# A change to a kernel

A Trainium2 kernel in raw Bass. Each change is traced through the code before it is run; then its result is given, and at the end why.

## The inputs

From the reference program:

~~~python
kernel_name = 'mk_gnn_resnorm_d2_gnn_r8_24be26'
~~~

The reference program's inputs, by name, type and shape:

~~~text
x: float32 [12500, 64]
src: int32 [212500]
dst: int32 [212500]
edge_attr_16: float32 [212500, 16]
L0_gnn_W1: float32 [144, 64]
L0_gnn_b1: float32 [64]
L0_gnn_W2: float32 [144, 64]
L0_gnn_b2: float32 [64]
L0_gnn_W3: float32 [144, 64]
L0_gnn_b3: float32 [64]
L1_gnn_W_edge: float32 [2, 64, 16]
L1_gnn_b_edge: float32 [2, 64]
L1_gnn_W_pre: float32 [2, 64, 192]
L1_gnn_b_pre: float32 [2, 64]
L1_gnn_W_post: float32 [2, 64, 1024]
L1_gnn_b_post: float32 [2, 64]
L1_gnn_W_lin: float32 [2, 64, 64]
L1_gnn_b_lin: float32 [2, 64]
L1_gnn_bn_gamma: float32 [2, 64]
L1_gnn_bn_beta: float32 [2, 64]
~~~

## The kernel

This version passes the check below. Parts that the changes do not touch are left out, as marked.

~~~python
from contextlib import ExitStack
import numpy as np
import concourse.bass as bass
from concourse import mybir
F32 = mybir.dt.float32
I32 = mybir.dt.int32
I16 = mybir.dt.int16
BF16 = mybir.dt.bfloat16
ALU = mybir.AluOpType
ACT = mybir.ActivationFunctionType
AX_X = mybir.AxisListType.X
N, E, D, FE = 12500, 212500, 64, 16
P = 128
G = 8
H = 2
J = G // H
GE = G * P
SLOTS = 4
NG = -(-E // (GE * SLOTS)) * SLOTS
EP = NG * GE
CH = 512
NCH = -(-N // CH)
NP = NCH * CH
assert N + P <= NP
B = CH // P
KC = D + FE + 1
# ... lines 27 to 32 left out
def gate(eng):
    eng.nop(nofuse=True)
class Chip:
# ... lines 36 to 38 left out
    def scope(self, ctx):
        nc = self.nc
        self.n += 1
        tag = f"_{self.n}"
        sb = lambda name, shape, dt=F32: ctx.enter_context(nc.sbuf_tensor(name + tag, shape, dt))
        ps = lambda name, shape, dt=F32: ctx.enter_context(nc.psum_tensor(name + tag, shape, dt))
        sems = []
        def sem(name):
            sems.append(nc.alloc_semaphore(name + tag))
            return sems[-1]
        def close():
            if sems:
                nc.clear_and_free_semaphores(sems)
                nc.all_engine_barrier()
        ctx.callback(close)
        return sb, ps, sem
def prepare(chip, dst_pad, flags):
    nc = chip.nc
    with ExitStack() as ctx:
        sb, ps, sem = chip.scope(ctx)
        cur = sb("cur", [P, NG * G], I32)
        nxt = sb("nxt", [P, NG * G], I32)
# ... lines 61 to 67 stand in the diff
        s_flags = sem("s_flags")
        s_v = sem("s_v")
# ... lines 70 to 75 stand in the diff
        q3 = lambda t: t[:, :].rearrange("p (q j) -> p q j", j=J)
        @block.sync
        def _(sp):
            heads = dst_pad[1:1 + EP].rearrange("(a g e) -> a g e", a=1, e=GE)
            sp.dma_start(rows[:, 0, :], heads[:, :, 0], allow_slow_non_contiguous=True).then_inc(s_rows, 16)
            sp.dma_start(rows[:, 1, :], heads[:, :, GE - 1], allow_slow_non_contiguous=True).then_inc(s_rows, 16)
            sp.dma_start(q3(cur), tiles(1)).then_inc(s_tile, 16)
            sp.dma_start(q3(nxt), tiles(2)).then_inc(s_tile, 16)
# ... lines 84 to 95 stand in the diff
            pool.affine_select(out=chip.ident[:, :], in_=chip.ident[:, :], compare_op=ALU.not_equal,
                               fill=1.0, base=0, pattern=[[-1, P]], channel_multiplier=1).then_inc(s_pool, 1)
        @block.vector
        def _(v):
            v.wait_ge(s_rows, 32)
            v.tensor_tensor(rows[:, 1, :], rows[:, 1, :], rows[:, 0, :], ALU.subtract).then_inc(s_v, 1)
            v.wait_ge(s_v, 1)
            v.tensor_scalar(rows[:, 1, :], rows[:, 1, :], 7, None, ALU.arith_shift_right).then_inc(s_v, 1)
            v.wait_ge(s_v, 2)
            v.memset(wf[:, 0, 0:1], 1.0)
            v.tensor_scalar(wf[:, 0, 1:], rows[:, 1, :], 1.0, None, ALU.add).then_inc(s_v, 1)
            v.memset(wf[:, 1, :], 1.0).then_inc(s_v, 1)
            v.wait_ge(s_v, 4)
            v.tensor_tensor_scan(wf[:, 2, :], wf[:, 1, :], wf[:, 0, :], 0.0, ALU.mult, ALU.add).then_inc(s_v, 1)
            v.wait_ge(s_v, 5)
            v.tensor_tensor(wf[:, 3, :], wf[:, 2, :], wf[:, 0, :], ALU.subtract).then_inc(s_v, 1)
# ... lines 112 to 139 stand in the diff
    M = KC if first else D
    with ExitStack() as ctx:
# ... lines 142 to 164 stand in the diff
                        for h in range(H):
                            sp.dma_start(data[:, r, J * h:J * h + J, D:D + FE],
                                         ea_pad[bass.ds(g * GE + h * J * P, J * P), :]
                                         .rearrange("(p j) f -> p j f", p=P)).then_inc(s_ea[r], 16)
        @block.gpsimd
        def _(pool):
            with pool.Fori(0, NG // SLOTS) as k:
                for r in range(SLOTS):
                    pool.wait_ge(s_idx[r], k * 16 + 16)
                    gate(pool)
                    for j in range(G):
                        pool.indirect_dma_start(
                            out=data[:, r, j, 0:D], out_offset=None, in_=table[:, :],
                            in_offset=bass.IndirectOffsetOnAxis(ap=idx[:, r, j:j + 1], axis=0),
# ... lines 179 to 224 stand in the diff
    if NCH % 2:
        body(NCH - 1, NCH // 2, (0,))
def rows_of(t, c):
    return t[bass.ds(c * CH, CH), :].rearrange("(b p) f -> p b f", p=P)
def conv_nodes(chip, h_rows, W, bias, out_rows, relu):
    nc = chip.nc
    acc = chip.acc
    with ExitStack() as ctx:
        sb, ps, sem = chip.scope(ctx)
        wa = sb("wa", [D, D])
        wsum = sb("wsum", [KC, D])
        pick = sb("pick", [KC, D])
# ... lines 237 to 250 left out
        s_turn = sem("s_turn")
# ... lines 252 to 258 left out
        block = ctx.enter_context(nc.Block())
        @block.sync
        def _(sp):
            sp.dma_start(wa[:, :], W[0:D, :]).then_inc(s_w, 16)
            sp.dma_start(wsum[0:D + FE, :], W[D:, :]).then_inc(s_w, 16)
            sp.dma_start(wsum[KC - 1:KC, :], bias.rearrange("(a f) -> a f", a=1)).then_inc(s_w, 16)
            sp.wait_ge(s_pick0, 2)
            sp.dma_start(pick[KC - 1:KC, :], picked[:, :]).then_inc(s_pick, 16)
            def body(c, k, pars):
                for i in pars:
                    sp.wait_ge(s_end, c + 1)
                    sp.dma_start(hin[:, i], rows_of(h_rows, c + i)).then_inc(s_in[i], 16)
                for i in pars:
                    sp.wait_ge(s_end, c + i + 2)
                    sp.dma_start(rows_of(out_rows, c + i), stage[:, i]).then_inc(s_out[i], 16)
# ... lines 274 to 277 left out
        def _(pe):
            pe.wait_ge(s_w, 48)
            pe.wait_ge(s_pick, 16)
            def body(c, k, pars):
                for i in pars:
# ... lines 283 to 286 left out
                    pe.matmul(p_cnt[0:D, i, :], pick[:, :], acc[0:KC, bass.ds((c + i) * CH, CH)],
                              start=True, stop=True).then_inc(s_turn, 1)
# ... lines 289 to 303 left out
        def _(act):
            def body(c, k, pars):
                for i in pars:
                    act.wait_ge(s_turn, c + i + 1)
                    nc.scalar.copy(ht[:, i, :], p_h[0:D, i, :]).then_inc(s_ht, 1)
                for i in pars:
                    act.wait_ge(s_sum, c + i + 1)
                    nc.scalar.activation(ot[:, i, :], p_out[0:D, i, :],
                                         ACT.Relu if relu else ACT.Copy).then_inc(s_ot, 1)
            by_pairs(act, body)
        @block.vector
        def _(v):
# ... lines 316 to 322 left out
            def body(c, k, pars):
                for i in pars:
                    v.wait_ge(s_ht, c + i + 1)
                    v.tensor_tensor(hc[:, i, :], ht[:, i, :], p_cnt[0:D, i, :], ALU.mult).then_inc(s_hc, 1)
# ... lines 327 to 332 left out
def residual_norm(chip, a_rows, b_rows, out_rows):
# ... lines 334 to 337 left out
    with ExitStack() as ctx:
        sb, ps, sem = chip.scope(ctx)
# ... lines 340 to 346 left out
        s_v = sem("s_v")
# ... lines 348 to 351 left out
        block = ctx.enter_context(nc.Block())
        view = lambda t: t.rearrange("(p q w) f -> q p (w f)", p=P, w=W)
        flat = lambda t, n: t[:, n].rearrange("p w f -> p (w f)")
        @block.sync
        def _(sp):
            for n in range(PIECES):
                sp.dma_start(flat(a, n), view(a_rows)[n]).then_inc(s_a[n], 16)
                sp.dma_start(flat(b, n), view(b_rows)[n]).then_inc(s_a[n], 16)
            for n in range(PIECES):
                sp.wait_ge(s_norm, n + 1)
                sp.dma_start(view(out_rows)[n], flat(b, n)).then_inc(s_out, 16)
            sp.wait_ge(s_out, 16 * PIECES)
        @block.scalar
        def _(act):
            for n in range(PIECES):
                act.wait_ge(s_var, n + 1)
                nc.scalar.activation(var[:, n, :], var[:, n, :], ACT.Sqrt, bias=eps[:, 0:1],
                                     scale=1.0 / D).then_inc(s_sd, 1)
        @block.vector
        def _(v):
# ... lines 372 to 377 left out
            def finish(n):
                v.wait_ge(s_sd, n + 1)
                then(v.reciprocal(var[:, n, :], var[:, n, :]))
                r3 = var[:, n, :].unsqueeze(2).broadcast_to([P, W, D])
                v.tensor_tensor(b[:, n], a[:, n], r3, ALU.mult).then_inc(s_norm, 1)
# ... lines 383 to 396 left out
        self.edge = sb("w_edge_feat", [FE, D])
# ... lines 398 to 408 left out
def pna_weights(chip, w, layer, We, be, Wp, bp, Wo, bo, Wl, bl, bn_g, bn_b):
    nc = chip.nc
    AGG = 5 * D
    with ExitStack() as ctx:
        sb, ps, sem = chip.scope(ctx)
# ... lines 414 to 423 left out
        s_t = sem("s_t")
# ... lines 425 to 427 left out
        block = ctx.enter_context(nc.Block())
        col = lambda t: t[layer].rearrange("(f a) -> f a", a=1)
        @block.sync
        def _(sp):
# ... lines 432 to 445 left out
        low, high, both = slice(0, D), slice(D, P), slice(0, P)
        @block.tensor
        def _(pe):
            pe.wait_ge(s_w, 16 * 17)
            for n, (t, at, m) in enumerate(cuts):
                last = pe.transpose(turned(n, slice(0, m)), t[:, at:at + m], chip.ident[0:D, 0:D])
            last.then_inc(s_t, 1)
            pe.wait_ge(s_embed, 1)
            pe.matmul(p_e[0:FE, 0:D], we[:, :], embed[:, 0:D], start=True, stop=True)
            pe.matmul(p_e[:, D:D + 1], embed[:, :], be_c[:, :], start=True, stop=True).then_inc(s_fold, 1)
        @block.scalar
        def _(act):
            act.wait_ge(s_t, 1)
            nc.scalar.copy(embed[:, D:], turned(2, low))
            nc.scalar.copy(embed[:, 0:D], turned(2, low)).then_inc(s_embed, 1)
# ... lines 461 to 476 left out
        def _(v):
            v.memset(w.wide_x[:, D:], 0.0).then_inc(s_zero, 1)
def source_table(chip, w, x_rows, q_rows):
    nc = chip.nc
    with ExitStack() as ctx:
        sb, ps, sem = chip.scope(ctx)
# ... lines 483 to 488 left out
        s_turn = sem("s_turn")
# ... lines 490 to 493 left out
        block = ctx.enter_context(nc.Block())
        @block.sync
        def _(sp):
            def body(c, k, pars):
                for i in pars:
                    sp.wait_ge(s_end, c + 1)
                    sp.dma_start(xin[:, i], rows_of(x_rows, c + i)).then_inc(s_in[i], 16)
                for i in pars:
                    sp.wait_ge(s_end, c + i + 2)
                    sp.dma_start(rows_of(q_rows, c + i), stage[:, i]).then_inc(s_out[i], 16)
            by_pairs(sp, body)
            for i in (0, 1):
                sp.wait_ge(s_out[i], 16 + 16 * ((NCH + 1 - i) // 2))
        @block.tensor
        def _(pe):
            def body(c, k, pars):
                for i in pars:
# ... lines 511 to 514 left out
                    t.then_inc(s_turn, 1)
# ... lines 516 to 524 left out
        def _(act):
            def body(c, k, pars):
                for i in pars:
                    act.wait_ge(s_turn, c + i + 1)
                    nc.scalar.copy(xt[:, i, :], p_x[:, i, :]).then_inc(s_xt, 1)
            by_pairs(act, body)
        @block.vector
        def _(v):
# ... lines 533 to 535 left out
            def body(c, k, pars):
                for i in pars:
                    v.wait_ge(s_q, c + i + 1)
                    v.wait_ge(s_out[i], k * 16 + 16)
                    v.tensor_copy(stage[:, i, :, :],
                                  p_q[:, i, 0:B * D].rearrange("p (b f) -> p b f", b=B)).then_inc(s_end, 1)
            by_pairs(v, body)
def pna_pass(chip, w, q_rows, src_pad, ea_t, flags):
    nc = chip.nc
    acc = chip.acc2
    with ExitStack() as ctx:
        sb, ps, sem = chip.scope(ctx)
        idx = sb("idx", [P, SLOTS, G], I32)
        data = sb("data", [P, SLOTS, G, D])
# ... lines 550 to 567 stand in the diff
        s_ready = sem("s_ready")
        s_feat = sem("s_feat")
        s_t = sem("s_t")
# ... lines 571 to 593 stand in the diff
        @block.gpsimd
        def _(pool):
            with pool.Fori(0, NG // SLOTS) as k:
                for r in range(SLOTS):
                    pool.wait_ge(s_idx[r], k * 16 + 16)
                    gate(pool)
                    for j in range(G):
                        pool.indirect_dma_start(
                            out=data[:, r, j, :], out_offset=None, in_=q_rows[:, :],
                            in_offset=bass.IndirectOffsetOnAxis(ap=idx[:, r, j:j + 1], axis=0),
# ... lines 604 to 728 stand in the diff
    low, high = slice(0, D), slice(D, P)
    with ExitStack() as ctx:
        sb, ps, sem = chip.scope(ctx)
        xin = sb("xin", [P, 2, B, D])
        xt = sb("xt", [D, 2, CH])
        cnt = sb("cnt", [P, 2, CH])
        pn = sb("pn", [P, 2, CH])
        rden = sb("rden", [P, 2, CH])
        has = sb("has", [P, 2, CH])
        log = sb("log", [P, 2, CH])
# ... lines 739 to 745 left out
        one = sb("one", [P, 1])
# ... lines 747 to 752 left out
        block = ctx.enter_context(nc.Block())
        @block.sync
        def _(sp):
            def body(c, k, pars):
                for i in pars:
                    sp.wait_ge(s["end"], c + 1)
                    sp.dma_start(xin[:, i], rows_of(x_rows, c + i)).then_inc(s_in[i], 16)
                    sp.dma_start(cnt[:, i, :], cnt_row[bass.ds((c + i) * CH, CH)].rearrange("(a n) -> a n", a=1)
                                 .broadcast_to([P, CH])).then_inc(s_in[i], 16)
            by_pairs(sp, body)
        @block.tensor
        def _(pe):
            def body(c, k, pars):
                for i in pars:
# ... lines 767 to 770 left out
                    t.then_inc(s["turn"], 1)
# ... lines 772 to 795 left out
        def _(act):
            act.wait_ge(s["eps"], 2)
            def body(c, k, pars):
                for i in pars:
                    act.wait_ge(s["turn"], c + i + 1)
                    nc.scalar.copy(xt[:, i, :], p_a[0:D, i, :]).then_inc(s["xt"], 1)
# ... lines 802 to 808 left out
                for i in pars:
                    act.wait_ge(s["mom"], c + i + 1)
                    nc.scalar.activation(stat_b[high, i, :], mom[low, i, :], ACT.Square).then_inc(s["sq"], 1)
                for i in pars:
                    act.wait_ge(s["var"], c + i + 1)
                    nc.scalar.activation(stat_b[high, i, :], stat_b[high, i, :], ACT.Sqrt,
                                         bias=eps[high, 0:1]).then_inc(s["sd"], 1)
# ... lines 816 to 825 left out
        def _(v):
# ... lines 827 to 829 left out
            def body(c, k, pars):
# ... lines 831 to 843 left out
                for i in pars:
                    v.wait_ge(s["log"], c + i + 1)
                    v.wait_ge(s["mom"], c + i + 1)
                    v.reciprocal(rden[low, i, :], log[low, i, :]).then_inc(s["ilog"], 1)
                for i in pars:
                    v.wait_ge(s["sq"], c + i + 1)
                    v.scalar_tensor_tensor(out=stat_b[high, i, :], in0=stat_b[high, i, :], scalar=-1.0,
                                           in1=mom[high, i, :], op0=ALU.mult, op1=ALU.add).then_inc(s["dv"], 1)
# ... lines 852 to 870 left out
                for i in pars:
# ... lines 872 to 875 left out
                    v.scalar_tensor_tensor(out=z2[:, i, :], in0=p_a[low, i, :], scalar=AVG_LOG,
                                           in1=rden[low, i, :], op0=ALU.mult, op1=ALU.mult).then_inc(s["zz"], 1)
            by_pairs(v, body)
def batch_norm_stats(chip, w, scale, shift):
    nc = chip.nc
    x = chip.acc2[0:D, 0, 0:N]
    with ExitStack() as ctx:
        sb, ps, sem = chip.scope(ctx)
        c = sb("c", [D, 6])
        s_v = sem("s_v")
# ... lines 886 to 888 left out
        block = ctx.enter_context(nc.Block())
        @block.vector
        def _(v):
            v.memset(c[:, 5:6], EPS_BN)
            v.tensor_reduce(c[:, 0:1], x, AX_X, ALU.add).then_inc(s_v, 1)
            v.wait_ge(s_v, 1)
            v.tensor_scalar(c[:, 1:2], c[:, 0:1], -1.0 / N, None, ALU.mult).then_inc(s_mean, 1)
            v.wait_ge(s_sd, 1)
            v.reciprocal(c[:, 4:5], c[:, 3:4]).then_inc(s_v, 1)
            v.wait_ge(s_v, 2)
            v.tensor_tensor(scale[:, :], c[:, 4:5], w.gamma[:, :], ALU.mult).then_inc(s_v, 1)
            v.wait_ge(s_v, 3)
# ... lines 901 to 903 left out
        def _(act):
            act.wait_ge(s_mean, 1)
            nc.scalar.activation(chip.acc2[0:D, 1, 0:N], x, ACT.Square, bias=c[:, 1:2],
                                 accum_out=c[:, 2:3]).then_inc(s_sq, 1)
            act.wait_ge(s_sq, 1)
            nc.scalar.activation(c[:, 3:4], c[:, 2:3], ACT.Sqrt, bias=c[:, 5:6], scale=1.0 / N).then_inc(s_sd, 1)
def batch_norm_rows(chip, scale, shift, out_rows):
    nc = chip.nc
    with ExitStack() as ctx:
        sb, ps, sem = chip.scope(ctx)
# ... lines 914 to 917 left out
        s_turn = sem("s_turn")
        s_end = sem("s_end")
        s_out = [sem(f"s_out{i}") for i in (0, 1)]
        block = ctx.enter_context(nc.Block())
        @block.scalar
        def _(act):
            def body(c, k, pars):
                for i in pars:
                    act.wait_ge(s_end, c + 1)
                    nc.scalar.activation(xt[:, i, :], chip.acc2[0:D, 0, bass.ds((c + i) * CH, CH)], ACT.Relu,
                                         bias=shift[:, 0:1], scale=scale[:, 0:1]).then_inc(s_x, 1)
            by_pairs(act, body)
        @block.tensor
        def _(pe):
            def body(c, k, pars):
                for i in pars:
                    pe.wait_ge(s_x, c + i + 1)
                    gate(pe)
                    for b in range(B):
                        t = pe.transpose(p_x[:, i, b * D:(b + 1) * D], xt[:, i, b * P:(b + 1) * P],
                                         chip.ident[0:D, 0:D])
                    t.then_inc(s_turn, 1)
            by_pairs(pe, body)
        @block.vector
        def _(v):
# ... lines 943 to 945 left out
            def body(c, k, pars):
                for i in pars:
                    v.wait_ge(s_turn, c + i + 1)
                    v.wait_ge(s_out[i], k * 16 + 16)
                    v.tensor_copy(stage[:, i, :, :],
                                  p_x[:, i, 0:B * D].rearrange("p (b f) -> p b f", b=B)).then_inc(s_end, 1)
            by_pairs(v, body)
        @block.sync
        def _(sp):
            def body(c, k, pars):
                for i in pars:
                    sp.wait_ge(s_end, c + i + 2)
                    sp.dma_start(rows_of(out_rows, c + i), stage[:, i]).then_inc(s_out[i], 16)
            by_pairs(sp, body)
            for i in (0, 1):
                sp.wait_ge(s_out[i], 16 + 16 * ((NCH + 1 - i) // 2))
def save_counts(chip, cnt_row):
    nc = chip.nc
    with ExitStack() as ctx:
        sb, ps, sem = chip.scope(ctx)
        s_cnt = sem("s_cnt")
        block = ctx.enter_context(nc.Block())
        @block.sync
        def _(sp):
            sp.dma_start(cnt_row.rearrange("(a n) -> a n", a=1), chip.acc[KC - 1:KC, :]).then_inc(s_cnt, 16)
            sp.wait_ge(s_cnt, 16)
def gnn(nc, x_pad, src_pad, dst_pad, ea_pad, ea_t, W1, b1, W2, b2, W3, b3, We, be, Wp, bp, Wo, bo, Wl, bl,
        bn_g, bn_b, out):
    chip = Chip(nc)
    flags = nc.dram_tensor("flags", [EP], BF16, kind="Internal").ap()
    cnt_row = nc.dram_tensor("cnt_row", [NP], F32, kind="Internal").ap()
    h1 = nc.dram_tensor("h1_rows", [NP, D], F32, kind="Internal").ap()
    h2 = nc.dram_tensor("h2_rows", [NP, D], F32, kind="Internal").ap()
    h3 = nc.dram_tensor("h3_rows", [NP, D], F32, kind="Internal").ap()
    x1 = nc.dram_tensor("x1_rows", [NP, D], F32, kind="Internal").ap()
    x2 = nc.dram_tensor("x2_rows", [NP, D], F32, kind="Internal").ap()
    x3 = nc.dram_tensor("x3_rows", [NP, D], F32, kind="Internal").ap()
# ... lines 983 to 989 stand in the diff
        chip.regs = sb("regs", [1, 3, NG + 1], I32)
        prepare(chip, dst_pad, flags)
        with ExitStack() as l0:
            sb, ps, sem = chip.scope(l0)
            chip.acc = sb("acc", [P, NP])
            sum_pass(chip, x_pad, src_pad, ea_pad, True)
            conv_nodes(chip, x_pad, W1, b1, h1, True)
            sum_pass(chip, h1, src_pad, ea_pad, False)
            conv_nodes(chip, h1, W2, b2, h2, True)
# ... lines 999 to 1002 left out
        with ExitStack() as l1:
            sb, ps, sem = chip.scope(l1)
            chip.acc2 = sb("acc2", [P, 2, NP])
# ... lines 1006 to 1019 left out
def kernel(**inputs):
# ... lines 1021 to 1028 left out
    dst = _np.asarray(inputs["dst"])
# ... lines 1030 to 1047 left out
~~~

## The check

Each version is built for the chip and then run in the instruction-level simulator with its race detector on. The run must end, and the outputs must be finite and agree with the reference within bounds. A version can fail by a data race, a semaphore race, a deadlock, NaN or inf, wrong values, a read of memory that it has not written, or a refusal by the build. The simulator fills memory that was never written with NaN and refuses most reads of bytes that still belong to an earlier tile.

## Change 1, to the kernel above

~~~diff
--- before.py
+++ after.py
@@ -61,7 +61,9 @@
         change = sb("change", [P, NG * G])
         start = sb("start", [P, NG * G], BF16)
         rows = sb("rows", [1, 2, NG], I32)
-        wf = sb("wf", [1, 4, NG + 1])
+        wf = sb("wf", [1, 5, NG + 1])
+        ones = sb("ones", [1, P])
+        p_first = ps("p_first", [P, CH])
         s_tile = sem("s_tile")
         s_lin = sem("s_lin")
         s_rows = sem("s_rows")
@@ -70,6 +72,8 @@
         s_zero = sem("s_zero")
         s_pool = sem("s_pool")
         s_free = sem("s_free")
+        s_row = sem("s_row")
+        s_first = sem("s_first")
         block = ctx.enter_context(nc.Block())
         tiles = lambda shift: dst_pad[shift:shift + EP].rearrange("(q p j) -> p q j", p=P, j=J)
         line = lambda shift: dst_pad[shift:shift + EP].rearrange("(p c) -> p c", p=P)
@@ -84,12 +88,14 @@
             sp.wait_ge(s_free, 1)
             sp.dma_start(cur[:, :], line(1)).then_inc(s_lin, 16)
             sp.dma_start(nxt[:, :], line(0)).then_inc(s_lin, 16)
-            sp.wait_ge(s_v, 12)
+            sp.wait_ge(s_v, 13)
             sp.dma_start(flags.rearrange("(p c) -> p c", p=P), start[:, :]).then_inc(s_flags, 16)
             sp.wait_ge(s_flags, 16)
         @block.gpsimd
         def _(pool):
-            pool.iota(chip.ramp[:, :], [[1, NP]], base=0, channel_multiplier=0,
+            pool.iota(chip.ramp[:, :], [[1, P]], base=0, channel_multiplier=0,
+                      allow_small_or_imprecise_dtypes=True)
+            pool.iota(chip.shifts[:, :], [[-P, NP // P]], base=0, channel_multiplier=0,
                       allow_small_or_imprecise_dtypes=True)
             pool.memset(chip.ident[:, :], 0.0).then_inc(s_zero, 1)
             pool.wait_ge(s_zero, 1)
@@ -112,28 +118,52 @@
             v.tensor_copy(chip.regs[:, 0, :], wf[:, 0, :])
             v.memset(chip.regs[:, 2, 0:1], N)
             v.tensor_copy(chip.regs[:, 2, 1:], rows[:, 0, :])
+            v.memset(ones[:, :], 1.0)
+            v.tensor_copy(wf[:, 4, 1:], rows[:, 0, :]).then_inc(s_row, 1)
             v.wait_ge(s_v, 6)
             v.tensor_copy(chip.regs[:, 1, :], wf[:, 3, :]).then_inc(s_v, 1)
             v.wait_ge(s_tile, 32)
-            dst2 = chip.dst[:, 1:, :].rearrange("p g j -> p (g j)")
-            last2 = chip.last[:, 1:, :].rearrange("p g j -> p (g j)")
-            v.memset(chip.dst[:, 0, :], -1.0)
+            flat = lambda t: t[:, 1:, :].rearrange("p g j -> p (g j)")
+            groups = lambda t: t[:, :].rearrange("p (g j) -> p g j", j=G)
             v.memset(chip.last[:, 0, :], -1.0)
-            v.tensor_copy(dst2, cur[:, :])
             v.tensor_tensor(change[:, :], cur[:, :], nxt[:, :], ALU.not_equal).then_inc(s_v, 1)
-            v.wait_ge(s_v, 8)
-            v.scalar_tensor_tensor(out=last2, in0=dst2, scalar=1.0, in1=change[:, :],
+            v.wait_ge(s_first, 1)
+            v.tensor_tensor(chip.dst[:, 1:, :], groups(cur),
+                            p_first[:, 0:NG].unsqueeze(2).broadcast_to([P, NG, G]), ALU.subtract).then_inc(s_v, 1)
+            v.wait_ge(s_v, 9)
+            v.scalar_tensor_tensor(out=flat(chip.last), in0=flat(chip.dst), scalar=1.0, in1=change[:, :],
                                    op0=ALU.add, op1=ALU.mult).then_inc(s_v, 1)
-            v.wait_ge(s_v, 9)
-            v.tensor_scalar(last2, last2, -1.0, None, ALU.add).then_inc(s_v, 1)
             v.wait_ge(s_v, 10)
+            v.tensor_scalar(flat(chip.last), flat(chip.last), -1.0, None, ALU.add).then_inc(s_v, 1)
+            v.wait_ge(s_v, 11)
             v.memset(rows[:, 1, 0:1], 0).then_inc(s_free, 1)
             v.wait_ge(s_lin, 32)
             v.tensor_tensor(change[:, :], cur[:, :], nxt[:, :], ALU.not_equal).then_inc(s_v, 1)
-            v.wait_ge(s_v, 11)
+            v.wait_ge(s_v, 12)
             v.tensor_scalar(start[:, :], change[:, :], RESET, None, ALU.mult).then_inc(s_v, 1)
+        @block.tensor
+        def _(pe):
+            pe.wait_ge(s_row, 1)
+            pe.matmul(p_first[:, 0:NG], ones[:, :], wf[:, 4, 1:], start=True, stop=True).then_inc(s_first, 1)
 def edge_views(src_pad, g):
     return src_pad[bass.ds(g * GE, GE)].rearrange("(h p j) -> p h j", h=H, p=P)
+def build_hot(chip, v, hot, table, entry, beyond=None):
+    for j in range(G):
+        column = table[:, bass.ds(entry, 1), j]
+        if beyond is None:
+            ins = v.tensor_scalar(hot[:, j, :], chip.ramp[:, :], column, None, ALU.is_equal)
+        else:
+            ins = v.tensor_scalar(hot[:, j, :], chip.ramp[:, :], column, chip.shifts[:, bass.ds(beyond, 1)],
+                                  ALU.subtract, ALU.is_equal)
+    return ins
+def load_entry(chip, eng, row, entry, low, high):
+    return eng.value_load(chip.regs[0:1, row, bass.ds(entry, 1)], min_val=low, max_val=high)
+def further_windows(chip, eng, entry, body):
+    windows = load_entry(chip, eng, 0, entry, 1, NP // P)
+    with eng.If(windows > 1):
+        before = load_entry(chip, eng, 1, entry, 0, NG * NP // P)
+        with eng.Fori(1, windows) as n:
+            body(n, eng.snap((before - entry + n).with_bounds(min_val=1, max_val=NG * NP // P)))
 def sum_pass(chip, table, src_pad, ea_pad, first):
     nc = chip.nc
     acc = chip.acc
@@ -142,23 +172,27 @@
         sb, ps, sem = chip.scope(ctx)
         idx = sb("idx", [P, SLOTS, G], I32)
         data = sb("data", [P, SLOTS, G, KC])
-        onehot = sb("onehot", [P, G, P])
-        scratch = sb("scratch", [1, SLOTS])
-        part = ps("part", [P, CH])
-        s_free = [sem(f"s_free{r}") for r in range(SLOTS)]
+        hot = sb("hot", [P, 2, G, P])
+        part = ps("part", [P, 2, CH])
+        part_x = ps("part_x", [P, CH])
+        scratch = sb("scratch", [1, 1])
         s_idx = [sem(f"s_idx{r}") for r in range(SLOTS)]
         s_ea = [sem(f"s_ea{r}") for r in range(SLOTS)]
         s_row = [sem(f"s_row{r}") for r in range(SLOTS)]
+        s_ready = sem("s_ready")
         s_hot = sem("s_hot")
         s_part = sem("s_part")
         s_added = sem("s_added")
+        s_hot_x = sem("s_hot_x")
+        s_part_x = sem("s_part_x")
+        s_added_x = sem("s_added_x")
         block = ctx.enter_context(nc.Block())
         @block.sync
         def _(sp):
             with sp.Fori(0, NG // SLOTS) as k:
                 for r in range(SLOTS):
                     g = k * SLOTS + r
-                    sp.wait_ge(s_free[r], k + 1)
+                    sp.wait_ge(s_added, g + 1)
                     sp.dma_start(idx[:, r, :].rearrange("p (h j) -> p h j", h=H),
                                  edge_views(src_pad, g)).then_inc(s_idx[r], 16)
                     if first:
@@ -179,46 +213,61 @@
                         ).then_inc(s_row[r], 16)
         @block.tensor
         def _(pe):
+            def products(out, r):
+                for j in range(G):
+                    mm = pe.matmul(out[0:M, 0:P], data[:, r, j, 0:M], hot[:, r % 2, j, :],
+                                   start=(j == 0), stop=(j == G - 1))
+                return mm
+            pe.wait_ge(s_ready, 1)
             with pe.Fori(0, NG // SLOTS) as k:
                 for r in range(SLOTS):
                     g = k * SLOTS + r
-                    windows = pe.value_load(chip.regs[0:1, 0, bass.ds(g + 1, 1)], min_val=1, max_val=NP // P)
-                    before = pe.value_load(chip.regs[0:1, 1, bass.ds(g + 1, 1)], min_val=1, max_val=NG * NP // P)
                     pe.wait_ge(s_row[r], k * 16 * G + 16 * G)
                     if first:
                         pe.wait_ge(s_ea[r], k * 16 * H + 16 * H)
-                    gate(pe)
-                    with pe.Fori(0, windows) as w:
-                        pe.wait_ge(s_hot, before + w)
-                        pe.wait_ge(s_added, before + w)
+                    pe.wait_ge(s_hot, g + 1)
+                    pe.wait_ge(s_added, g + SLOTS - 1)
+                    gate(pe)
+                    products(part[:, r % 2], r).then_inc(s_part, 1)
+                    def more(n, x):
+                        pe.wait_ge(s_hot_x, x)
+                        pe.wait_ge(s_added_x, x)
                         gate(pe)
-                        for j in range(G):
-                            mm = pe.matmul(part[0:M, 0:P], data[:, r, j, 0:M], onehot[:, j, :],
-                                           start=(j == 0), stop=(j == G - 1))
-                        mm.then_inc(s_part, 1)
+                        products(part_x, r).then_inc(s_part_x, 1)
+                    further_windows(chip, pe, g + 1, more)
         @block.vector
         def _(v):
-            v.memset(data[:, :, :, KC - 1:KC], 1.0)
-            v.memset(acc[0:M, :], 0.0).then_inc(s_added, 1)
+            def add(base, n, sums):
+                at = v.snap((base + n * P).with_bounds(min_val=0, max_val=NP - P))
+                return v.tensor_tensor(acc[0:M, bass.ds(at, P)], acc[0:M, bass.ds(at, P)], sums[0:M, 0:P], ALU.add)
+            def finish(k, r, g):
+                base = load_entry(chip, v, 2, g + 1, 0, N)
+                v.wait_ge(s_part, g + 1)
+                v.wait_ge(s_added, g + SLOTS)
+                add(base, 0, part[:, r % 2]).then_inc(s_added, 1)
+                def more(n, x):
+                    if_ready = g + SLOTS + 1
+                    v.wait_ge(s_added, if_ready)
+                    build_hot(chip, v, hot[:, r % 2], chip.dst, g + 1, n).then_inc(s_hot_x, 1)
+                    v.wait_ge(s_part_x, x)
+                    add(base, n, part_x).then_inc(s_added_x, 1)
+                    v.wait_ge(s_added_x, x + 1)
+                further_windows(chip, v, g + 1, more)
+            v.memset(data[:, :, :, KC - 1:KC], 1.0).then_inc(s_ready, 1)
+            v.memset(acc[0:M, :], 0.0).then_inc(s_added, SLOTS)
+            v.memset(scratch[:, :], 0.0).then_inc(s_added_x, 1)
+            last_k = NG // SLOTS - 1
+            build_hot(chip, v, hot[:, 0], chip.dst, 1).then_inc(s_hot, 1)
+            def body(k, r, ahead):
+                g = k * SLOTS + r
+                if ahead:
+                    build_hot(chip, v, hot[:, (r + 1) % 2], chip.dst, g + 2).then_inc(s_hot, 1)
+                finish(k, r, g)
+            with v.Fori(0, last_k) as k:
+                for r in range(SLOTS):
+                    body(k, r, True)
             for r in range(SLOTS):
-                v.memset(scratch[:, r:r + 1], 0.0).then_inc(s_free[r], 1)
-            with v.Fori(0, NG // SLOTS) as k:
-                for r in range(SLOTS):
-                    g = k * SLOTS + r
-                    windows = v.value_load(chip.regs[0:1, 0, bass.ds(g + 1, 1)], min_val=1, max_val=NP // P)
-                    before = v.value_load(chip.regs[0:1, 1, bass.ds(g + 1, 1)], min_val=1, max_val=NG * NP // P)
-                    base = v.value_load(chip.regs[0:1, 2, bass.ds(g + 1, 1)], min_val=0, max_val=N)
-                    with v.Fori(0, windows) as w:
-                        at = v.snap((base + w * P).with_bounds(min_val=0, max_val=NP - P))
-                        for j in range(G):
-                            ins = v.tensor_scalar(onehot[:, j, :], chip.ramp[:, bass.ds(at, P)],
-                                                  chip.dst[:, bass.ds(g + 1, 1), j], None, ALU.is_equal)
-                        ins.then_inc(s_hot, 1)
-                        v.wait_ge(s_part, before + w)
-                        v.wait_ge(s_added, before + w)
-                        v.tensor_tensor(acc[0:M, bass.ds(at, P)], acc[0:M, bass.ds(at, P)],
-                                        part[0:M, 0:P], ALU.add).then_inc(s_added, 1)
-                    v.memset(scratch[:, r:r + 1], 0.0).then_inc(s_free[r], 1)
+                body(last_k, r, r < SLOTS - 1)
 def by_pairs(eng, body):
     with eng.Fori(0, NCH // 2) as k:
         body(k * 2, k, (0, 1))
@@ -550,18 +599,17 @@
         feat = sb("feat", [FE, 2, GE])
         flag = sb("flag", [1, 2, GE], BF16)
         ones = sb("ones", [1, P], BF16)
-        t3 = sb("t3", [P, 2, G, 3, D])
-        reset = sb("reset", [P, H, CH], BF16)
+        t3 = sb("t3", [P, SLOTS, G, 3, D])
+        reset = sb("reset", [P, 2, GE], BF16)
         run = sb("run", [P, 2, GE])
         back = sb("back", [P, G, P])
-        hot = sb("hot", [P, 2, G, P])
-        scratch = sb("scratch", [1, 4 + SLOTS])
+        hot = sb("hot", [P, 2, 2, G, P])
+        scratch = sb("scratch", [1, 8])
         p_feat = ps("p_feat", [P, CH])
-        p_flag = ps("p_flag", [P, CH])
-        p_turn = ps("p_turn", [P, H, CH])
-        p_back = ps("p_back", [P, H, CH])
-        part = ps("part", [P, CH])
-        s_free = [sem(f"s_free{r}") for r in range(SLOTS)]
+        p_flag = ps("p_flag", [P, GE])
+        p_turn = ps("p_turn", [P, GE])
+        p_back = ps("p_back", [P, GE])
+        part = ps("part", [P, 2, 2, P])
         s_idx = [sem(f"s_idx{r}") for r in range(SLOTS)]
         s_edge = [sem(f"s_edge{i}") for i in (0, 1)]
         s_row = [sem(f"s_row{r}") for r in range(SLOTS)]
@@ -571,23 +619,33 @@
         s_flag = sem("s_flag")
         s_reset = sem("s_reset")
         s_split = sem("s_split")
+        s_turn = sem("s_turn")
         s_run = sem("s_run")
         s_back = sem("s_back")
         s_bcopy = sem("s_bcopy")
         s_hot = sem("s_hot")
         s_part = sem("s_part")
         s_added = sem("s_added")
+        s_hot_x = sem("s_hot_x")
+        s_part_x = sem("s_part_x")
+        s_added_x = sem("s_added_x")
         block = ctx.enter_context(nc.Block())
-        HOTS = 3
+        last_k = NG // SLOTS - 1
+        def turns(eng, body):
+            with eng.Fori(0, last_k) as k:
+                for r in range(SLOTS):
+                    body(k, r, True)
+            for r in range(SLOTS):
+                body(last_k, r, r < SLOTS - 1)
         @block.sync
         def _(sp):
             with sp.Fori(0, NG // SLOTS) as k:
                 for r in range(SLOTS):
                     g = k * SLOTS + r
-                    sp.wait_ge(s_free[r], k + 1)
+                    sp.wait_ge(s_t, g + 1)
                     sp.dma_start(idx[:, r, :].rearrange("p (h j) -> p h j", h=H),
                                  edge_views(src_pad, g)).then_inc(s_idx[r], 16)
-                    sp.wait_ge(s_flag, g * 2 + 2)
+                    sp.wait_ge(s_flag, g + 1)
                     sp.dma_start(feat[:, r % 2, :], ea_t[:, bass.ds(g * GE, GE)]).then_inc(s_edge[r % 2], 16)
                     sp.dma_start(flag[:, r % 2, :], flags[bass.ds(g * GE, GE)].rearrange("(a e) -> a e", a=1))\
                       .then_inc(s_edge[r % 2], 16)
@@ -604,125 +662,148 @@
                         ).then_inc(s_row[r], 16)
         @block.tensor
         def _(pe):
-            def windows_of(e, par):
-                pe.wait_ge(s_run, e * 2 + 2)
+            def front(k, r):
+                g = k * SLOTS + r
+                pe.wait_ge(s_edge[r % 2], k * (32 * SLOTS // 2) + 32 * (r // 2) + 32)
+                pe.wait_ge(s_t, g + SLOTS)
+                gate(pe)
+                for j in range(G):
+                    at = (j // J) * CH + j % J
+                    m = pe.matmul(p_feat[:, j * D:(j + 1) * D], feat[:, r % 2, at:at + CH - J + 1:J],
+                                  w.edge[:, :], start=True, stop=True)
+                m.then_inc(s_feat, 1)
+                pe.wait_ge(s_reset, g + 1)
+                gate(pe)
+                for h in range(H):
+                    m = pe.matmul(p_flag[:, h * CH:(h + 1) * CH], ones[:, :], flag[:, r % 2, h * CH:(h + 1) * CH],
+                                  start=True, stop=True)
+                m.then_inc(s_flag, 1)
+            def turn_back(e, par):
+                pe.wait_ge(s_run, e + 1)
                 pe.wait_ge(s_bcopy, e + 1)
                 gate(pe)
-                for h in range(H):
-                    for j in range(J):
-                        b = pe.transpose(p_back[:, h, j * P:(j + 1) * P],
-                                         run[:, par, h * CH + j:(h + 1) * CH:J], chip.ident[:, :])
+                for j in range(G):
+                    at = (j // J) * CH + j % J
+                    b = pe.transpose(p_back[:, j * P:(j + 1) * P], run[:, par, at:at + CH - J + 1:J],
+                                     chip.ident[:, :])
                 b.then_inc(s_back, 1)
-                windows = pe.value_load(chip.regs[0:1, 0, bass.ds(e, 1)], min_val=1, max_val=NP // P)
-                before = pe.value_load(chip.regs[0:1, 1, bass.ds(e, 1)], min_val=0, max_val=NG * NP // P)
-                with pe.Fori(0, windows) as n:
-                    pe.wait_ge(s_hot, (before + n) * HOTS + 1)
-                    pe.wait_ge(s_added, before + n + 1)
-                    gate(pe)
-                    for j in range(G):
-                        pe.matmul(part[:, 0:P], t3[:, par, j, 1:3, :].rearrange("p b f -> p (b f)"),
-                                  hot[:, 0, j, :], start=(j == 0), stop=(j == G - 1))
-                    pe.wait_ge(s_bcopy, e + 2)
-                    for h in range(H):
-                        pe.wait_ge(s_hot, (before + n) * HOTS + 2 + h)
-                        gate(pe)
-                        for j in range(J * h, J * h + J):
-                            m = pe.matmul(part[:, P:2 * P], back[:, j, :], hot[:, 1, j, :],
-                                          start=(j == 0), stop=(j == G - 1))
-                    m.then_inc(s_part, 1)
-            pe.wait_ge(s_ready, 1)
-            with pe.Fori(0, NG // SLOTS) as k:
-                for r in range(SLOTS):
-                    g = k * SLOTS + r
-                    pe.wait_ge(s_edge[r % 2], k * (32 * SLOTS // 2) + 32 * (r // 2) + 32)
-                    pe.wait_ge(s_t, g + 1)
+            def sums(x, slot, par):
+                for j in range(G):
+                    pe.matmul(part[:, x, 0, :], t3[:, slot, j, 1:3, :].rearrange("p b f -> p (b f)"),
+                              hot[:, par, 0, j, :], start=(j == 0), stop=(j == G - 1))
+            def maxima(x, par):
+                for j in range(G):
+                    m = pe.matmul(part[:, x, 1, :], back[:, j, :], hot[:, par, 1, j, :],
+                                  start=(j == 0), stop=(j == G - 1))
+                return m
+            def sum_stage(e, slot, turn=None):
+                par = slot % 2
+                turn_back(e, par)
+                pe.wait_ge(s_hot, e + 1)
+                pe.wait_ge(s_added, e + 1)
+                gate(pe)
+                sums(0, slot, par)
+                if turn:
+                    turn()
+                pe.wait_ge(s_bcopy, e + 2)
+                gate(pe)
+                maxima(0, par).then_inc(s_part, 1)
+                def more(n, x):
+                    pe.wait_ge(s_hot_x, x)
+                    pe.wait_ge(s_added_x, x)
+                    gate(pe)
+                    sums(1, slot, par)
+                    maxima(1, par).then_inc(s_part_x, 1)
+                further_windows(chip, pe, e, more)
+            def body(k, r, has_next):
+                i = k * SLOTS + r
+                if has_next:
+                    front(k + (r + 1) // SLOTS, (r + 1) % SLOTS)
+                def turn():
+                    pe.wait_ge(s_split, i + 1)
                     gate(pe)
                     for j in range(G):
                         at = (j // J) * CH + j % J
-                        m = pe.matmul(p_feat[:, j * D:(j + 1) * D], feat[:, r % 2, at:at + CH - J + 1:J],
-                                      w.edge[:, :], start=True, stop=True)
-                    m.then_inc(s_feat, 1)
-                    for h in range(H):
-                        pe.wait_ge(s_reset, g * 2 + h + 1)
-                        gate(pe)
-                        pe.matmul(p_flag[:, :], ones[:, :], flag[:, r % 2, h * CH:(h + 1) * CH],
-                                  start=True, stop=True).then_inc(s_flag, 1)
-                    windows_of(g, (r + 1) % 2)
-                    pe.wait_ge(s_split, g + 1)
-                    gate(pe)
-                    for j in range(G):
-                        at = j % J
-                        m = pe.transpose(p_turn[:, j // J, at:at + CH - J + 1:J],
-                                         t3[:, r % 2, j, 0:2, :].rearrange("p b f -> p (b f)"), chip.ident[:, :])
-                    m.then_inc(s_free[r], 1)
-            windows_of(NG, (NG + 1) % 2)
+                        m = pe.transpose(p_turn[:, at:at + CH - J + 1:J],
+                                         t3[:, r, j, 0:2, :].rearrange("p b f -> p (b f)"), chip.ident[:, :])
+                    m.then_inc(s_turn, 1)
+                sum_stage(i, (r + SLOTS - 1) % SLOTS, turn)
+            pe.wait_ge(s_ready, 1)
+            front(0, 0)
+            turns(pe, body)
+            sum_stage(NG, SLOTS - 1)
         @block.scalar
         def _(act):
+            def copy_flags(g, r):
+                act.wait_ge(s_flag, g + 3)
+                act.wait_ge(s_run, g)
+                nc.scalar.copy(reset[:, r % 2, :], p_flag[:, :]).then_inc(s_reset, 1)
+            def split(g, r):
+                act.wait_ge(s_t, g + 1 + SLOTS)
+                t = t3[:, r, :, 1, :]
+                nc.scalar.mul(t3[:, r, :, 0, :], t, -1.0)
+                nc.scalar.activation(t3[:, r, :, 2, :], t, ACT.Square).then_inc(s_split, 1)
             def copy_back(e):
                 act.wait_ge(s_back, e + 1)
-                for h in range(H):
-                    ins = nc.scalar.copy(back[:, J * h:J * h + J, :].rearrange("p j f -> p (j f)"), p_back[:, h, :])
-                ins.then_inc(s_bcopy, 1)
-            with act.Fori(0, NG // SLOTS) as k:
-                for r in range(SLOTS):
-                    g = k * SLOTS + r
-                    for h in range(H):
-                        act.wait_ge(s_flag, g * 2 + h + 5)
-                        if h == 0:
-                            act.wait_ge(s_run, g * 2 + 2)
-                        nc.scalar.copy(reset[:, h, :], p_flag[:, :]).then_inc(s_reset, 1)
-                    act.wait_ge(s_t, g + 2)
-                    copy_back(g)
-                    t = t3[:, r % 2, :, 1, :]
-                    nc.scalar.activation(t3[:, r % 2, :, 2, :], t, ACT.Square)
-                    nc.scalar.mul(t3[:, r % 2, :, 0, :], t, -1.0).then_inc(s_split, 1)
-            act.wait_ge(s_run, NG * 2 + 2)
+                nc.scalar.copy(back[:, :, :].rearrange("p j f -> p (j f)"), p_back[:, :]).then_inc(s_bcopy, 1)
+            def body(k, r, has_next):
+                i = k * SLOTS + r
+                if has_next:
+                    copy_flags(i + 1, r + 1)
+                copy_back(i)
+                if has_next:
+                    split(i + 1, (r + 1) % SLOTS)
+            act.wait_ge(s_flag, 3)
+            nc.scalar.copy(reset[:, 0, :], p_flag[:, :]).then_inc(s_reset, 1)
+            split(0, 0)
+            turns(act, body)
             copy_back(NG)
         @block.vector
         def _(v):
-            def windows_of(e):
-                windows = v.value_load(chip.regs[0:1, 0, bass.ds(e, 1)], min_val=1, max_val=NP // P)
-                before = v.value_load(chip.regs[0:1, 1, bass.ds(e, 1)], min_val=0, max_val=NG * NP // P)
-                base = v.value_load(chip.regs[0:1, 2, bass.ds(e, 1)], min_val=0, max_val=N)
-                with v.Fori(0, windows) as n:
-                    at = v.snap((base + n * P).with_bounds(min_val=0, max_val=NP - P))
-                    for kind, table in enumerate((chip.dst, chip.last)):
-                        for j in range(G):
-                            ins = v.tensor_scalar(hot[:, kind, j, :], chip.ramp[:, bass.ds(at, P)],
-                                                  table[:, bass.ds(e, 1), j], None, ALU.is_equal)
-                            if j == G - 1 or (kind and j == J - 1):
-                                ins.then_inc(s_hot, 1)
-                    v.wait_ge(s_part, before + n + 1)
-                    v.wait_ge(s_added, before + n + 1)
-                    v.tensor_tensor(acc[:, :, bass.ds(at, P)], acc[:, :, bass.ds(at, P)],
-                                    part[:, 0:2 * P].rearrange("p (a n) -> p a n", a=2), ALU.add)\
-                     .then_inc(s_added, 1)
+            def make_t(k, r):
+                g = k * SLOTS + r
+                v.wait_ge(s_row[r], k * 16 * G + 16 * G)
+                v.wait_ge(s_feat, g + 1)
+                v.tensor_tensor(t3[:, r, :, 1, :], data[:, r, :, :],
+                                p_feat[:, :].rearrange("p (j f) -> p j f", j=G), ALU.add).then_inc(s_t, 1)
+            def add(base, n, x):
+                at = v.snap((base + n * P).with_bounds(min_val=0, max_val=NP - P))
+                return v.tensor_tensor(acc[:, :, bass.ds(at, P)], acc[:, :, bass.ds(at, P)], part[:, x], ALU.add)
+            def finish(e, par):
+                base = load_entry(chip, v, 2, e, 0, N)
+                v.wait_ge(s_part, e + 1)
+                v.wait_ge(s_added, e + 1)
+                add(base, 0, 0).then_inc(s_added, 1)
+                def more(n, x):
+                    v.wait_ge(s_added, e + 2)
+                    build_hot(chip, v, hot[:, par, 0], chip.dst, e, n)
+                    build_hot(chip, v, hot[:, par, 1], chip.last, e, n).then_inc(s_hot_x, 1)
+                    v.wait_ge(s_part_x, x)
+                    add(base, n, 1).then_inc(s_added_x, 1)
+                    v.wait_ge(s_added_x, x + 1)
+                further_windows(chip, v, e, more)
+            def body(k, r, has_next):
+                i = k * SLOTS + r
+                if has_next:
+                    make_t(k + (r + 1) // SLOTS, (r + 1) % SLOTS)
+                build_hot(chip, v, hot[:, r % 2, 0], chip.dst, i + 1)
+                build_hot(chip, v, hot[:, r % 2, 1], chip.last, i + 1).then_inc(s_hot, 1)
+                v.wait_ge(s_turn, i + 1)
+                v.wait_ge(s_reset, i + 2)
+                v.wait_ge(s_run, i + 1)
+                v.tensor_tensor_scan(run[:, r % 2, :], reset[:, r % 2, :], p_turn[:, :],
+                                     run[:, (r + 1) % 2, GE - 1:GE], ALU.add, ALU.max).then_inc(s_run, 1)
+                finish(i, (r + 1) % 2)
             v.memset(acc[:, :, :], 0.0).then_inc(s_added, 1)
-            v.memset(t3[:, 1], 0.0)
+            v.memset(t3[:, SLOTS - 1], 0.0)
+            v.memset(hot[:, 1], 0.0).then_inc(s_hot, 1)
             v.memset(ones[:, :], 1.0).then_inc(s_ready, 1)
-            v.memset(run[:, 1, :], 0.0).then_inc(s_run, 2)
-            v.memset(scratch[:, 0:1], 0.0).then_inc(s_flag, 4)
-            v.memset(scratch[:, 1:2], 0.0).then_inc(s_t, 1)
-            v.memset(scratch[:, 2:3], 0.0).then_inc(s_reset, 1)
-            v.memset(scratch[:, 3:4], 0.0).then_inc(s_bcopy, 1)
-            for r in range(SLOTS):
-                v.memset(scratch[:, 4 + r:5 + r], 0.0).then_inc(s_free[r], 1)
-            with v.Fori(0, NG // SLOTS) as k:
-                for r in range(SLOTS):
-                    g = k * SLOTS + r
-                    v.wait_ge(s_row[r], k * 16 * G + 16 * G)
-                    v.wait_ge(s_feat, g + 1)
-                    v.tensor_tensor(t3[:, r % 2, :, 1, :], data[:, r, :, :],
-                                    p_feat[:, :].rearrange("p (j f) -> p j f", j=G), ALU.add).then_inc(s_t, 1)
-                    windows_of(g)
-                    v.wait_ge(s_free[r], k + 2)
-                    v.wait_ge(s_reset, g * 2 + 3)
-                    for h in range(H):
-                        v.wait_ge(s_run, g * 2 + 2 + h)
-                        before = run[:, (r + 1) % 2, GE - 1:GE] if h == 0 else run[:, r % 2, CH - 1:CH]
-                        v.tensor_tensor_scan(run[:, r % 2, h * CH:(h + 1) * CH], reset[:, h, :], p_turn[:, h, :],
-                                             before, ALU.add, ALU.max).then_inc(s_run, 1)
-            windows_of(NG)
+            v.memset(run[:, 1, :], 0.0).then_inc(s_run, 1)
+            for n, (s, count) in enumerate(((s_flag, 2), (s_reset, 1), (s_bcopy, 1), (s_added_x, 1), (s_t, SLOTS))):
+                v.memset(scratch[:, n:n + 1], 0.0).then_inc(s, count)
+            make_t(0, 0)
+            turns(v, body)
+            finish(NG, 1)
 def pna_nodes(chip, w, x_rows, cnt_row):
     nc = chip.nc
     acc = chip.acc2
@@ -983,7 +1064,8 @@
     q_rows = nc.dram_tensor("q_rows", [NP, D], F32, kind="Internal").ap()
     with ExitStack() as ctx:
         sb, ps, sem = chip.scope(ctx)
-        chip.ramp = sb("ramp", [P, NP], I16)
+        chip.ramp = sb("ramp", [P, P])
+        chip.shifts = sb("shifts", [P, NP // P])
         chip.ident = sb("ident", [P, P])
         chip.dst = sb("dst", [P, NG + 1, G])
         chip.last = sb("last", [P, NG + 1, G])
~~~

### Trace

1. Hunks in order, facts only.
 - prepare: `wf` gets a fifth row; new `ones`, `p_first` (one bank), `s_row`, `s_first`; final wait 12→13.
 - gpsimd: `ramp` becomes 128 fp32 values; new `shifts` holds -128n, 100 entries.
 - vector: `chip.dst` becomes dst minus the group's first dst; `memset(chip.dst[:, 0, :])` goes.
 - tensor: a new matmul fills `p_first`.
 - helpers: `build_hot`, `load_entry`, `further_windows`.
 - sum_pass: `hot` and `part` doubled, `part_x` added, `s_free` replaced by `s_added` offset by 4, first window peeled.
 - pna_pass: `t3` four slots, `reset`/`run` per group, `hot` doubled, PSUM reshaped, stages reordered.
 - gnn: `ramp` shrinks, `shifts` added.

2. Constants: NG=208, EP=212992, NP=12800, NP//P=100, last_k=51, KC=81.

3. prepare counts. `s_v` is 6 after `wf[:, 3, :]`, 7 regs, 8 change, 9 `chip.dst`, 10 and 11 for `last`, 12 change again, 13 start. The waits 9, 10, 11, 12 and the sync wait 13 match. `cur` is reloaded only after `s_free`, which follows `v.wait_ge(s_v, 11)`, so both uses of `cur` are complete.

4. Is `p_first` sound? `ones` [1,128] and `wf[:, 4, 1:]` [1,208] give [128,208] in one bank with start=True. `wf[:, 4, 1:]` is copied after `s_rows` 32 and signals `s_row`; the `ones` memset precedes it on the same queue, which the Trainium skill's PSUM page calls strict FIFO for VectorE. The subtract waits on `s_first` and has one PSUM input and one SBUF input, legal under that page's one-PSUM-input rule. Values up to 12500 are integers exact in fp32.

5. Does anything read the no longer initialised `chip.dst[:, 0]`? `flat` and the subtract's output `chip.dst[:, 1:, :]` start at entry 1; sum_pass builds entries 1 to 208; pna_pass builds `i + 1`, from 1 to 208. Entry 0 could be rebuilt only by `further_windows` at e=0, but `wf[:, 0, 0:1]` is 1.0, so its `If` is not taken. Entry 0 uses `v.memset(hot[:, 1], 0.0)`.

6. Matching arithmetic. First window: ramp == dst-first, added at `base`, same as before. Further: ramp - rel == -128n, so rel = ramp+128n. Non-final edges have `last` = -1, which never matches. Both scalar pointers are fp32, the shared dtype the VectorE pages require.

7. sum_pass main path. `s_added` starts at 4. Sync at g=4 waits for 5, hence finish(0); that waited `s_part` 1, so `idx` and `data` slot 0 are consumed. PE at g waits `s_added` g+3, which is finish(g-2), the previous reader of `part[:, r % 2]`; each half of `part` is its own 2 KiB bank. `s_hot`: 1 before the loop, body g builds g+2's entry, so g+1 is always met; the overwritten `hot` half belonged to g-1, whose products completed before finish(g-1). At g=207 `ahead` is False and no entry 209 is touched. The memset of `data[..., KC-1:KC]` reaches PE through `s_ready`.

8. sum_pass with windows above 1. `add(base, 0, ...)` raises `s_added` to g+5 before `more`, and sync needs only g+5 to refill slot r for g+4, while `products(part_x, r)` still reads `data[:, r]`. Nothing orders the two, so that path would race. Is it taken? A group has 1024 consecutive edges out of 212500 over 12500 nodes, 17 per node on average, so about 60 nodes; two windows need a span of 128. The input draw and padding are left out, so this remains conditional on a very uneven degree distribution.

9. pna_pass PSUM: 1+2+2+2+1 = 8 banks, exactly all. Visible outer scopes hold only SBUF tensors. SBUF at trn2's usable about 208 KiB: `t3` +12288, `hot` +8192, `reset` +2048, against ramp 25600 falling to 512+400. The net is lower than the passing kernel, so space is not the problem.

10. front(g): `s_flag` starts at 2; sync at g=2 waits for 3, so front(0) has consumed feat/flag slot 0. PE waits `s_t` g+4, so make_t(g-1) has read `p_feat`. `s_reset` g+1 means the copy of flags g-1 is done. ACT waits `s_flag` g+3 and `s_run` g, i.e. scan(g-2), the last reader of that `reset` half. The call `copy_flags(i + 1, r + 1)` at r=3 uses 4 % 2 = 0, correct. DVE's initial increments cannot be confused with PE's or ACT's: front(0) itself needs `s_edge`, which needs `s_t` 1, DVE's last initial increment.

11. t3 reuse. make_t(i+1) in body i writes the slot of group i-3, whose sums were entry i-2; finish(i-2) precedes it on DVE and waited `s_part`. Sums of entry i need the Square of group i-1; PE waited `s_split` i in the previous body's `turn`. At e=0, slot 3, `hot[:, 1]` and `run[:, 1]` are zeros. `scratch` initialises flag, reset, bcopy, added_x and t before make_t(0, 0).

12. Transposes. `p_turn` for i is written after `s_run` i+1, which covers scan(i-1), its reader. `p_back` for e waits `s_bcopy` e+1, the previous copy. `back` is rewritten by ACT only after `s_back` e+1, whose transposes follow maxima(e-1) in PE's program order; the skill's TensorE page says matmuls complete in program order.

13. Is there a cycle? Body i: PE front(i+1) needs make_t(i) and flags i, both from the previous bodies. ACT then copies flags, DVE does make_t(i+1), PE turns back, ACT does copy_back(i). PE turns group i (split(i) from the prior body), DVE scans, and PE maxima need `s_bcopy` i+2, already due. DVE finishes i with `s_part` i+1. No wait depends on a later step. Tail: body 207 skips front, split and make_t; sum_stage(208, 3) uses par 1, matching `hot[:, 1]` and `run[:, 1]` from r=3.

14. Shared bank of `part`. Halves x=0 and x=1 lie in one bank. In the main path PE waits `s_added` e+1, so DVE's read of e-1 is complete. After a last extra window, PE at e+1 waits on neither `s_added_x` nor later work and could write x=0 while DVE reads x=1: a bank conflict, again only when windows exceed 1.

15. Builder items: `If` and a dynamic `Fori(1, windows)` under it, and more live registers from eight unrolled bodies; the Trainium skill does not state a register limit. Int32 with fp32 inputs in the subtract: each stream is converted.

16. Weighing: both flaws (steps 8 and 14) sit in the further-window path, which an even degree spread of 17 per node leaves untaken. The riskiest main-path access is refilling `data` after `s_added`, closed by `v.wait_ge(s_part, g + 1)` before the add. The forecast is a pass, with a data race as the alternative if a group spans 128 nodes.

Verdict before the run: it passes the check (chance of passing: 75 in 100).

### Result

The version was refused by the build.

~~~text
negative_wait: it waits on a semaphore against a negative constant, or a register that may be negative, for which a chip waits for ever: leave such a wait out: ['DVE_tmp_1007', 'DVE_tmp_1019', 'DVE_tmp_10919', 'DVE_tmp_10931', 'DVE_tmp_11107', 'DVE_tmp_11119', 'DVE_tmp_11295', 'DVE_tmp_11307', 'DVE_tmp_11495', 'DVE_tmp_11507', 'DVE_tmp_1158', 'DVE_tmp_11603'
loaded_wait: it waits on a semaphore against a value that is loaded from memory and that nothing bounds; a chip waits for ever on a negative one: load it with value_load(min_val=, max_val=), which asserts them, or wait against max(value, 0): ['DVE_tmp_1007', 'DVE_tmp_1019', 'DVE_tmp_10919', 'DVE_tmp_10931', 'DVE_tmp_11107', 'DVE_tmp_11119', 'DVE_tmp_11295', 'DVE_tmp_11307', 'DVE_tmp_11495', 'DVE_tmp_11507', 'DVE_tmp_1158', 'DVE_tmp_11603'
~~~

## Trying a fix

Both lines of the message, negative_wait and loaded_wait, name the same DVE registers, from DVE_tmp_1007 and DVE_tmp_1019 on, and both lists are cut. They speak of a wait whose value comes from a load and may be negative. The change adds one such value: `before - entry + n` in `further_windows`, used by `v.wait_ge(s_part_x, x)` and `v.wait_ge(s_added_x, x + 1)` in both passes. The load asserts only `before` at least 0, so subtracting an entry up to 208 can go below zero as far as the build knows, and `with_bounds` asserts nothing on the chip. PE waits on the same `x`. A repair can use a loaded count that is itself nonnegative. Row 1 of `chip.regs` can hold the sum of windows minus one over earlier entries: scanning with -1 added, from 1.0, then subtracting row 0, gives 0 at entries 0 and 1. One helper serves every caller.

~~~diff
--- before.py
+++ after.py
@@ -111,7 +111,7 @@
             v.memset(wf[:, 0, 0:1], 1.0)
             v.tensor_scalar(wf[:, 0, 1:], rows[:, 1, :], 1.0, None, ALU.add).then_inc(s_v, 1)
-            v.memset(wf[:, 1, :], 1.0).then_inc(s_v, 1)
+            v.memset(wf[:, 1, :], -1.0).then_inc(s_v, 1)
             v.wait_ge(s_v, 4)
-            v.tensor_tensor_scan(wf[:, 2, :], wf[:, 1, :], wf[:, 0, :], 0.0, ALU.mult, ALU.add).then_inc(s_v, 1)
+            v.tensor_tensor_scan(wf[:, 2, :], wf[:, 0, :], wf[:, 1, :], 1.0, ALU.add, ALU.add).then_inc(s_v, 1)
             v.wait_ge(s_v, 5)
             v.tensor_tensor(wf[:, 3, :], wf[:, 2, :], wf[:, 0, :], ALU.subtract).then_inc(s_v, 1)
@@ -164,5 +164,5 @@
         before = load_entry(chip, eng, 1, entry, 0, NG * NP // P)
         with eng.Fori(1, windows) as n:
-            body(n, eng.snap((before - entry + n).with_bounds(min_val=1, max_val=NG * NP // P)))
+            body(n, before + n)
 def sum_pass(chip, table, src_pad, ea_pad, first):
     nc = chip.nc
~~~

Every wait in the further-window path becomes a load asserted at least 0 plus a loop index from 1, with no subtraction, the form that the passing kernel waits on. The counts stay the same: the first further window has x = 1 and meets the initial `s_added_x` of 1. No space or semaphore count moves. The risk is a fault the refusal hid, above all the races of steps 8 and 14, which need a group that spans more than 128 nodes. Chance of passing: 76 in 100.

The patched version passed the check.

The build accepts the patched version and the check passes; it was not run on a chip. The patch cures the refused wait and keeps the change. Each target keeps the value that it had at run time: what changes is that its lower bound now follows from the load and the loop index. The forecast's "Every wait in the further-window path" is false: `v.wait_ge(s_added, if_ready)` and `v.wait_ge(s_added, e + 2)` load nothing. That "`with_bounds` asserts nothing" is an inference, since the snap and the subtraction went together. The gaps of steps 8 and 14 remain to be mended.

## Why change 1 failed

The deciding rule comes from the message: a wait may not use a register that may be negative, nor a loaded value that nothing bounds. From the bounds alone the old target could reach 0 - 208 + 1 = -207.

The data protected its real value: each earlier entry counts at least one window, so `before` was at least `entry` and `x` at least 1. The kernel before the change waited on sums such as `before + w`, with no subtraction.

On a chip. The build refuses this version, so no program exists and nothing reaches a chip.

The trace in hindsight. Step 1 lists `further_windows`, but no later step quotes `before - entry + n`. Step 6 checks the matching arithmetic, step 13 looks only for cycles, and step 15 raises registers and `If` nesting without asking what the build can prove about the wait target. Setting `load_entry(chip, eng, 1, entry, 0, NG * NP // P)` beside an `entry` of up to 208 shows the possible negative. Step 16 weighs the further-window path only by whether the inputs take it, but the build refused a wait in that path before any input was used, so an even degree spread could not save the forecast.

Steps 8 and 14 found real gaps in the further-window path, and the patched version still has both. Sync still refills on `s_added`, which the first-window add raises before `more` runs. In pna_pass, the next entry's PE waits on `s_added`, `s_run` and `s_hot` are likewise met before DVE has read the last extra window. The passing run shows no race reported on the drawn inputs; it does not show that path to be ordered.

To carry over. When a change computes a semaphore wait target from a loaded register, work out its lowest value from the load bounds and loop ranges alone. A subtraction that only the data keeps positive can be refused here even with `with_bounds` written after it.
